# A change to a kernel

A Trainium2 kernel in raw Bass. Each change is traced through the code before it is run; then its result is given, and at the end why.

## The inputs

From the reference program:

~~~python
kernel_name = 'mk_macaron_d1_jaxref_r4_55c593'
_drawn_inputs = setup_inputs
def setup_inputs(seed: int=0):
    np.random.seed(seed)
    _w = jnp.asarray
    def _L0_attn_setup():
        import jax, jax.numpy as jnp
        import numpy as np
        B, L, D = (4, 512, 512)
        E, N, DT, DC = (1024, 16, 128, 4)
        EPS = 1e-05
        key = jax.random.key(seed)
        ks = jax.random.split(key, 12)
        s = lambda k, shape, scale: jax.random.normal(k, shape, jnp.float32) * scale
        return {'x': jax.random.normal(ks[0], (B, L, D), jnp.float32), 'norm_w': jnp.ones((D,), jnp.float32), 'W_skip': s(ks[1], (E, D), 0.02), 'W_in': s(ks[2], (E, D), 0.02), 'conv_w': s(ks[3], (E, 1, DC), 0.1), 'conv_b': jnp.zeros((E,), jnp.float32), 'Wd1': s(ks[4], (DT, E), 0.02), 'Wd2': s(ks[5], (E, DT), 0.02), 'bd2': jnp.zeros((E,), jnp.float32), 'WB': s(ks[6], (N, E), 0.02), 'WC': s(ks[7], (N, E), 0.02), 'A_log': s(ks[8], (E, N), 0.5), 'W_D': jnp.ones((E,), jnp.float32), 'W_out': s(ks[9], (D, E), 0.02)}
    _L0_attn_in = _L0_attn_setup()
    def _L0_ffn_setup():
        import jax, jax.numpy as jnp
        import numpy as np
        def _sparsify_2to4(h):
            B, S, I = h.shape
            g = h.reshape(B, S, I // 4, 4)
            a = jnp.abs(g)
            _, idx = jax.lax.top_k(a, 2)
            pos = jnp.arange(4)
            mask = (pos == idx[..., 0:1]) | (pos == idx[..., 1:2])
            return (g * mask.astype(g.dtype)).reshape(B, S, I)
        key = jax.random.key(seed)
        k1, k2, k3, k4 = jax.random.split(key, 4)
        B, S, H, I = (4, 512, 512, 2048)
        x = jax.random.normal(k1, (B, S, H), dtype=jnp.float32)
        w_gate = jax.random.normal(k2, (H, I), dtype=jnp.float32) / np.sqrt(H)
        w_up = jax.random.normal(k3, (H, I), dtype=jnp.float32) / np.sqrt(H)
        w_down = jax.random.normal(k4, (I, H), dtype=jnp.float32) / np.sqrt(I)
        return {'x': x, 'w_gate': w_gate, 'w_up': w_up, 'w_down': w_down}
    _L0_ffn_in = _L0_ffn_setup()
    _d = {'L0_attn_x': _L0_attn_in['x'], 'L0_attn_norm_w': _L0_attn_in['norm_w'], 'L0_attn_W_skip': _L0_attn_in['W_skip'], 'L0_attn_W_in': _L0_attn_in['W_in'], 'L0_attn_conv_w': _L0_attn_in['conv_w'], 'L0_attn_conv_b': _L0_attn_in['conv_b'], 'L0_attn_Wd1': _L0_attn_in['Wd1'], 'L0_attn_Wd2': _L0_attn_in['Wd2'], 'L0_attn_bd2': _L0_attn_in['bd2'], 'L0_attn_WB': _L0_attn_in['WB'], 'L0_attn_WC': _L0_attn_in['WC'], 'L0_attn_A_log': _L0_attn_in['A_log'], 'L0_attn_W_D': _L0_attn_in['W_D'], 'L0_attn_W_out': _L0_attn_in['W_out'], 'L0_ffn_w_gate': _L0_ffn_in['w_gate'], 'L0_ffn_w_up': _L0_ffn_in['w_up'], 'L0_ffn_w_down': _L0_ffn_in['w_down']}
    _x0 = _d['L0_attn_x']
    _d['L0_attn_x'] = jax.random.normal(jax.random.fold_in(jax.random.key(seed), 1), (8, 512, 512), dtype=_x0.dtype)
    del _x0
    return _d
def setup_inputs(seed=0):
    import zlib
    import numpy as np
    out = dict(_drawn_inputs(seed))
    spreads = {'L0_attn_norm_w': (1.0, 0.2),
     'L0_attn_conv_b': (0.0, 0.1),
     'L0_attn_bd2': (0.0, 0.1),
     'L0_attn_W_D': (1.0, 0.2)}
    factors = {}
    for name, (base, spread) in spreads.items():
        noise = np.random.default_rng([zlib.crc32(name.encode()), seed]).standard_normal(out[name].shape)
        drawn = base * np.exp(spread * noise) if base else spread * noise
        out[name] = jnp.asarray(drawn.astype(out[name].dtype))
    for name, factor in factors.items():
        out[name] = (out[name] * factor).astype(out[name].dtype)
    return out
~~~

## The kernel

This version passes the check below. Parts that the changes do not touch are left out, as marked.

~~~python
import numpy as np
import concourse.bass as bass
from concourse import mybir
from contextlib import ExitStack
B, L, D = 8, 512, 512
E, N, DT, DC = 1024, 16, 128, 4
I = 2048
P = 128
KD = D // P
KE = E // P
HE = KE // 2
CHUNKS = KE // 2
QUADS = I // (4 * P)
STEP = 2 * QUADS
FFN = QUADS * STEP
GROUPS = 2 * N
HALF = N * HE
UNITS = 2 * HALF
RING = 4
BANKS = 2
EXP_LEAD = 1
MAINS = 3
SIDES = 3
SLOTS = 3
RAWS = 8
AHEAD = SLOTS - 1
ROWS = 3
EPS = 1e-05
C_NORM = 0
C_CW = C_NORM + KD
C_CB = C_CW + KE * DC
C_BD = C_CB + KE
C_AL = C_BD + KE
C_WD = C_AL + KE * N
SMALL = C_WD + KE
ORDER = (("G", 0), ("G", 1), ("G", 2), ("G", 3), ("F", 0), ("G", 4), ("F", 1), ("G", 5), ("F", 2), ("G", 6), ("F", 3),
         ("G", 7), ("F", 4), ("F", 5), ("F", 6), ("F", 7))
PRODUCTS = len(ORDER) * FFN
G_HOME = ("g", "r1", "g", "r1", "g", "g", "g", "g")
F_HOME = ("r0", "r1", "r0", "r1", "r0", "r1", "g", "r0")
WIN_TICKS, DOWN_TICKS = (3, 3, 4, 4), (6, 7, 8, 9)
# ... lines 42 to 51 stand in the diff
        for n in range(PRODUCTS):
            self.product_at += [None] * PAUSES.get(n, 0)
            self.tick_of[n] = len(self.product_at)
            self.product_at.append(n)
        self.product_at += [None] * LAST_TICKS
        self.ticks = len(self.product_at)
        self.jobs_at = [[] for _ in range(self.ticks)]
# ... lines 59 to 61 left out
        self.middle = [(a + b) // 2 for a, b in zip(STARTS, STARTS[1:])]
        self.place_projections()
        norms = [(self.tick_of[FFN * i] - LEAD, kind, b, LEAD) for i, (kind, b) in enumerate(ORDER)]
        norms += [(self.norm_m[b], "M", b, LEAD) for b in range(B)]
# ... lines 66 to 68 left out
        self.norms = [(kind, b) for _, kind, b, _ in norms]
        self.norm_of = {key: i for i, key in enumerate(self.norms)}
        self.scale_at = {}
        for i, (tick, kind, b, _) in enumerate(norms):
            self.jobs_at[tick].append(("msum", i))
            self.jobs_at[tick + 1].append(("mean", i))
            self.jobs_at[tick + 3].append(("vsum", i))
            self.jobs_at[tick + 4].append(("var", i))
            self.scale_at[tick + 6] = i
        for s, base in enumerate(self.base):
            for j in range(4):
                self.jobs_at[base + WIN_TICKS[j]].append(("win", s, j))
            for t in range(KD):
                self.jobs_at[base + DOWN_TICKS[t]].append(("down", s, t))
        self.dl_at = {}
# ... lines 84 to 95 stand in the diff
            self.jobs_at[origin + chain["bc"] + 1].append(("fold", b))
            for e in range(HE):
                self.jobs_at[origin + chain["dl"] + (e // 2 if chain is SLOW else 0)].append(("dl", b, e))
                self.jobs_at[STARTS[b] + 8 + e // 2].append(("dl", b, HE + e))
            late = STARTS[b] + 8
            self.first_at[origin + chain["first"]] = (b, 0)
            self.first_at[late + 2] = (b, 1)
# ... lines 103 to 109 stand in the diff
            for t in range(KD):
                self.jobs_at[after + t].append(("out", b, 0, t))
                self.jobs_at[STARTS[b + 1] + 3 + t].append(("out", b, 1, t))
        self.side = [key for jobs in self.jobs_at for key in jobs]
        self.index = {key: k for k, key in enumerate(self.side)}
        self.tick_of_job = {key: tick for tick, jobs in enumerate(self.jobs_at) for key in jobs}
        self.norm_var = {i: self.index["var", i] for i in range(len(norms))}
        self.place_units()
        self.place_weights()
    def rate(self, b):
        return 1 if b else 2
    def place_projections(self):
        busy = [self.tick_of[FFN * i] - LEAD for i in range(len(ORDER))]
        self.norm_m, self.project, self.project_end = [], [], []
        for b in range(B):
            first = self.end_of("G", b)
            if b:
                first = max(first + 4, self.project_end[b - 1] + 4, STARTS[b - 1] - 6)
            while any(abs(first - start) < LEAD for start in busy):
# ... lines 129 to 135 stand in the diff
        vector = {"mean": 2.3, "down": 0.6, "out": 0.7, "win": 0.6, "in": 2.1}
        tensor = {"dt": 6.9, "bc": 1.8, "fold": 0.9, "msum": 0.9, "mean": 0.9, "vsum": 0.9, "var": 0.9, "dl": 0.9, "win": 0.7}
        unit = 1.86
        def other(tick):
            jobs = self.jobs_at[tick - 1]
            cost = sum(vector.get(key[0], 0) for key in jobs)
# ... lines 142 to 146 left out
        def work(tick):
            return 2.8 * (self.product_at[tick] is not None) + sum(tensor.get(key[0], 3.5) for key in self.jobs_at[tick])
        self.units_at = [range(0)] * self.ticks
        done = 0
        for b in range(B):
            for first, end in ((STARTS[b], self.middle[b]), (self.middle[b], STARTS[b + 1])):
                ticks = range(first, end)
# ... lines 154 to 162 left out
                    total += max(0.0, level * work(t) - other(t)) / unit
                    upto = start + min(HALF, int(total + 0.5)) if t < end - 1 else start + HALF
                    self.units_at[t] = range(done, upto)
                    done = upto
        assert done == B * UNITS
        self.tick_of_unit = {u: tick for tick, units in enumerate(self.units_at) for u in units}
# ... lines 169 to 175 stand in the diff
        loads.sort()
        self.mam = [key for _, key, _ in loads]
        self.mam_index = {key: g for g, key in enumerate(self.mam)}
        self.mam_last = [last for _, _, last in loads]
def pair_of(n):
    return 2 * (n // 4) + n % 2
# ... lines 182 to 188 left out
def build(nc, x_in, ffn_w, down_w, mam_w, out_w, wdt_in, wbc_in, wd2_in, small_in, out):
# ... lines 190 to 192 left out
    plan = Plan()
    index = plan.index
    with ctx:
        def sb(name, shape, dt=f32):
            return ctx.enter_context(nc.sbuf_tensor(name, shape, dt))
        def pb(name):
            return ctx.enter_context(nc.psum_tensor(name, [P, L], f32))
        bc_dram = nc.dram_tensor("bc_dram", [2, 2 * N, L], f32).ap()
        x1_dram = nc.dram_tensor("x1_dram", [B, P, KD, L], f32).ap()
        skip_dram = nc.dram_tensor("skip_dram", [B, P, KE, L], f32).ap()
        u_dram = nc.dram_tensor("u_dram", [2, P, KE, L], f32).ap()
        hl_dram = nc.dram_tensor("hl_dram", [QUADS, 4, 2, P, 2, KD, P], f32).ap()
        wunit = [sb(f"wunit{k}", [P, 2, KD, P], r32) for k in range(SLOTS)]
        wdown = [sb(f"wdown{t}", [P, 4, P]) for t in range(KD)]
        wmam = [sb(f"wmam{k}", [P, KE, P]) for k in range(2)]
        wbc = sb("wbc", [P, KE, 2 * N])
        wd2 = sb("wd2", [P, E])
        small = sb("small", [P, SMALL])
        aneg = sb("aneg", [P, KE, N])
        ones = sb("ones", [P, 2 * N])
        pick = sb("pick", [P, P])
        eps = sb("eps", [P, 2])
        res = {name: sb(f"res_{name}", [P, KD, L]) for name in ("g", "r0", "r1")}
        zhi = sb("zhi", [P, KD, L], r32)
        zlo = sb("zlo", [P, KD, L], r32)
        zm = sb("zm", [P, KD, L])
        xm = sb("xm", [P, KD, L])
        h = [sb(f"h{k}", [P, 4, L]) for k in range(2)]
        ab = sb("ab", [P, 4, L])
        cmp = sb("cmp", [P, 6, L], bf16)
        signs = sb("signs", [P, 2, P], bf16)
        fold = sb("fold", [P, 2 * N])
        bcp = sb("bcp", [P, L])
        y = sb("y", [P, KE, L])
        delta = sb("delta", [P, KE, L])
        du = sb("du", [P, KE, L])
        Bb = [sb(f"Bb{k}", [P, L]) for k in range(ROWS)]
        Cb = [sb(f"Cb{k}", [P, L]) for k in range(ROWS)]
        db = [sb(f"db{k}", [P, L]) for k in range(RING)]
        pr = [sb(f"pr{k}", [P, L]) for k in range(RING)]
        cv = [sb(f"cv{k}", [P, L]) for k in range(2)]
        skb = sb("skb", [P, L])
        sq = sb("sq", [P, KD, L])
        parts, rt, rs = sq[:, 0, :], sq[:, 1, :], sq[:, 2, :]
        dts = sb("dts", [P, L])
        raw = [y[:, k, :].rearrange("p (k m) -> p k m", k=KD) for k in range(RAWS)]
        bcs = cv[0][0:2 * N, :]
        halves = (slice(0, HE), slice(HE, KE))
        main = [pb(f"main{k}") for k in range(MAINS)]
        side = [pb(f"side{k}") for k in range(SIDES)]
        decay = [pb(f"decay{k}") for k in range(BANKS)]
        sem = {name: ctx.enter_context(nc.semaphore(name)) for name in (
            "product_ready", "side_ready", "gate_read", "up_read", "part_ready",
            "magnitude_ready", "quad_compared",
            "squares_ready", "quarter_ready", "root_ready", "scaled", "high_part_ready", "normed_ready",
            "decay_ready", "input_ready", "state_ready", "weighted_ready", "sum_ready",
            "conv_begun", "conv_step", "u_ready",
            "first_term_ready", "du_ready", "gated_ready",
            "const_ready", "aneg_ready", "high_ready", "split_ready",
            "params_loaded", "x_loaded_g", "x_loaded_r1", "x1_stored", "m_loaded", "res_loaded_0", "res_loaded_1", "out_stored",
            "skip_stored", "u_stored_0", "u_stored_1", "u_loaded_0", "u_loaded_1", "u_loaded_2",
            "skip_loaded_0", "skip_loaded_1", "bc_stored",
            *(f"side_read_{k}" for k in range(SIDES)),
            *(f"b_loaded_{k}" for k in range(ROWS)), *(f"c_loaded_{k}" for k in range(ROWS)),
            *(f"unit_loaded_{k}" for k in range(SLOTS)), *(f"raw_loaded_{k}" for k in range(RAWS)),
            *(f"split_stored_{k}" for k in range(SLOTS)), *(f"down_loaded_{t}" for t in range(KD)),
            *(f"mam_loaded_{k}" for k in range(2)))}
        PARAMS, CONSTANTS = 3, 17
        block = ctx.enter_context(nc.Block())
        def wait_job(eng, key):
            eng.wait_ge(sem["side_ready"], index[key] + 1)
# ... lines 264 to 269 stand in the diff
        def bank_of(key):
            return side[index[key] % SIDES]
        def read_of(key):
            return sem[f"side_read_{index[key] % SIDES}"]
        def u_stores(b, e):
            return 4 * (b - 1) + e // 2 if b else 0
        def loads_of(home, kind, b):
            return sum(G_HOME[j] == home for j in range(b + 1))
        @block.sync
        def _(sp):
            def weights_at(n):
                s, q = divmod(n % FFN, STEP)
                return s, pair_of(q), is_up(q)
            def load_unit(n):
                sp.dma_start(wunit[n % SLOTS][:].bitcast(f32), hl_dram[weights_at(n)]).then_inc(sem[f"unit_loaded_{n % SLOTS}"], 16)
            def load_raw(n):
                sp.dma_start(raw[n % RAWS], ffn_w[weights_at(n)]).then_inc(sem[f"raw_loaded_{n % RAWS}"], 16)
            def store_split(n):
                sp.wait_ge(sem["split_ready"], n + 1)
                sp.dma_start(hl_dram[weights_at(n)], wunit[n % SLOTS][:].bitcast(f32)).then_inc(sem[f"split_stored_{n % SLOTS}"], 16)
            def load_down(s, t):
# ... lines 291 to 297 stand in the diff
                sp.dma_start(res[home][:], x_in[b]).then_inc(sem[f"x_loaded_{home}"], 16)
            def load_res(b):
                sp.dma_start(res[F_HOME[b]][:], x1_dram[b]).then_inc(sem[f"res_loaded_{b % 2}"], 16)
            def stored_x1(b):
                sp.wait_ge(sem["x1_stored"], 16 * (b + 1))
            for dst, src in ((small[:], small_in), (wbc[:], wbc_in), (wd2[:], wd2_in)):
                sp.dma_start(dst, src).then_inc(sem["params_loaded"], 16)
# ... lines 305 to 314 left out
            for tick in range(plan.ticks):
                n = plan.product_at[tick]
                jobs = plan.jobs_at[tick - 1] if tick else []
                for key in plan.jobs_at[tick - 2] if tick > 1 else []:
                    if key[0] == "skip":
                        wait_read(sp, key)
                        sp.dma_start(skip_dram[key[1]][:, key[2], :], skb[:]).then_inc(sem["skip_stored"], 16)
                    if key[0] == "fold":
                        wait_read(sp, key)
                        sp.dma_start(bc_dram[key[1] % 2], bcs).then_inc(sem["bc_stored"], 16)
                for key in plan.jobs_at[tick - 5] if tick > 4 else []:
                    if key[0] == "in" and key[1]:
                        b, e = key[1:]
                        sp.wait_ge(sem["u_ready"], KE * b + e + 1)
                        sp.dma_start(u_dram[b % 2][:, e, :], cv[e % 2][:]).then_inc(sem[f"u_stored_{e % 2}"], 16)
                if n is not None:
                    if n < FFN and n + RAWS - 2 < FFN:
                        if n >= 2:
                            sp.wait_ge(sem["split_ready"], n - 1)
                        load_raw(n + RAWS - 2)
                    if n + 2 < FFN:
                        store_split(n + 2)
                    if FFN <= n + AHEAD < PRODUCTS:
                        k = (n + AHEAD) % SLOTS
# ... lines 339 to 346 left out
                for g in range(len(plan.mam) - 2):
# ... lines 348 to 350 left out
                for b in range(B):
                    g_end = plan.end_of("G", b)
                    f_end = plan.end_of("F", b)
                    if tick == g_end:
                        for t in (KD - 2, KD - 1):
                            wait_read(sp, ("down", 4 * plan.ffn_of["G", b] + 3, t))
                        sp.dma_start(x1_dram[b], res[G_HOME[b]][:]).then_inc(sem["x1_stored"], 16)
# ... lines 358 to 371 left out
                    if tick == f_end:
                        for t in (KD - 2, KD - 1):
                            wait_read(sp, ("down", 4 * plan.ffn_of["F", b] + 3, t))
                        sp.dma_start(out[b], res[F_HOME[b]][:]).then_inc(sem["out_stored"], 16)
                    if tick == f_end + 2 and b < 5 and F_HOME[b] == F_HOME[b + (3 if b == 4 else 2)]:
                        sp.wait_ge(sem["out_stored"], 16 * (b + 1))
                        load_res(b + (3 if b == 4 else 2))
                    if b and tick == max(plan.project_end[b - 1] + 2, plan.end_of("G", b) + 2):
                        wait_job(sp, ("skip", b - 1, KE - 1))
                        stored_x1(b)
                        sp.dma_start(xm[:], x1_dram[b]).then_inc(sem["m_loaded"], 16)
                for b in range(B):
                    if tick == plan.middle[b] + 1:
                        sp.wait_ge(sem["skip_stored"], 16 * KE * (b + 1))
                        sp.wait_ge(sem["decay_ready"], UNITS * b + HALF)
                        sp.dma_start(delta[:, halves[0], :], skip_dram[b][:, halves[0], :]).then_inc(sem["skip_loaded_0"], 16)
                    if tick == STARTS[b + 1] + 1:
                        sp.wait_ge(sem["decay_ready"], UNITS * (b + 1))
                        sp.dma_start(delta[:, halves[1], :], skip_dram[b][:, halves[1], :]).then_inc(sem["skip_loaded_1"], 16)
                        if b + 1 < B:
                            sp.wait_ge(sem["input_ready"], UNITS * (b + 1))
                            sp.dma_start(du[:, halves[1], :], u_dram[(b + 1) % 2][:, halves[1], :]).then_inc(sem["u_loaded_2"], 16)
                    if b + 1 < B and tick == max(plan.out_at[b, 0] + KD, plan.tick_of_job["in", b + 1, KE - 1] + 6):
                        for k in range(2):
                            sp.wait_ge(sem[f"u_stored_{k}"], 16 * 4 * (b + 1))
                        sp.wait_ge(sem["input_ready"], UNITS * b + HALF)
                        sp.dma_start(du[:, halves[0], :], u_dram[(b + 1) % 2][:, halves[0], :]).then_inc(sem["u_loaded_0"], 16)
                        wait_job(sp, ("out", b, 0, KD - 1))
                        sp.dma_start(y[:, halves[0], :], u_dram[(b + 1) % 2][:, halves[1], :]).then_inc(sem["u_loaded_1"], 16)
            for name, count in (("out_stored", B), ("x1_stored", B), ("skip_stored", B * KE), ("u_stored_0", 4 * (B - 1)),
                                ("u_stored_1", 4 * (B - 1)), ("bc_stored", B)):
                sp.wait_ge(sem[name], 16 * count)
        @block.tensor
        def _(pe):
            def product(n):
                i = n // FFN
                if n >= MAINS:
                    pe.wait_ge(sem["up_read" if is_up(n - MAINS) else "gate_read"], pair_of(n - MAINS) + 1)
                if i == 0:
                    pe.wait_ge(sem["split_ready"], n + 1)
# ... lines 412 to 421 left out
            def side_bank(key):
                k = index[key]
                if k >= SIDES:
                    pe.wait_ge(sem[f"side_read_{k % SIDES}"], k // SIDES)
                return side[k % SIDES]
            def quarters(key, x):
                bank = side_bank(key)
                for k in range(KD):
                    mm = nc.tensor.matmul(bank[2 * N * k:2 * N * (k + 1), :], ones[:], x[:, k, :], start=True, stop=True)
                    mm.then_inc(sem["quarter_ready" if k < KD - 1 else "side_ready"], 1)
            def sum_x(key):
                kind, b = plan.norms[key[1]]
                if kind == "G":
                    pe.wait_ge(sem[f"x_loaded_{G_HOME[b]}"], 16 * loads_of(G_HOME[b], kind, b))
                if kind == "F":
                    for t in (KD - 2, KD - 1):
                        wait_read(pe, ("out", b, 1, t))
                if kind == "M":
# ... lines 440 to 444 left out
                quarters(key, {"G": res[G_HOME[b]], "F": res[F_HOME[b]], "M": xm if b else res["g"]}[kind])
# ... lines 446 to 448 left out
            def total(key):
                bank = side_bank(key)
                wait_read(pe, ({"mean": "msum", "var": "vsum"}[key[0]], key[1]))
                nc.tensor.matmul(bank[:], pick[:], parts, start=True, stop=True).then_inc(sem["side_ready"], 1)
            def wins(key):
                _, s, j = key
                bank = side_bank(key)
                if j == 0:
                    pe.wait_ge(sem["quad_compared"], s + 1)
                for k, (c, sign) in enumerate((((0, 0), (1, 0), (2, 0)), ((0, 1), (3, 0), (4, 0)),
                                               ((1, 0), (3, 0), (5, 1)), ((2, 0), (4, 0), (5, 0)))[j]):
                    mm = nc.tensor.matmul(bank[:], signs[:, sign, :], cmp[:, c, :], start=(k == 0), stop=(k == 2))
                mm.then_inc(sem["side_ready"], 1)
            def down(key):
                _, s, t = key
                bank = side_bank(key)
# ... lines 465 to 468 left out
                for j in range(4):
                    mm = nc.tensor.matmul(bank[:], wdown[t][:, j, :], h[s % 2][:, j, :], start=(j == 0), stop=(j == 3))
                mm.then_inc(sem["side_ready"], 1)
            def weights(key):
                g = plan.mam_index[key]
                pe.wait_ge(sem[f"mam_loaded_{g % 2}"], 16 * (g // 2 + 1))
                return wmam[g % 2]
# ... lines 476 to 485 stand in the diff
            def project_out(key):
                _, b, half, t = key
                bank = side_bank(key)
                for c in range(2):
                    w = weights(("out", b, 2 * half + c))
                    for odd in range(2):
                        e = HE * half + 2 * c + odd
                        pe.wait_ge(sem["gated_ready"], KE * b + e + 1)
                        mm = nc.tensor.matmul(bank[:], w[:, odd * KD + t, :], y[:, e, :], start=(c + odd == 0), stop=(c + odd == 2))
                mm.then_inc(sem["side_ready"], 1)
            def u_of(b, e):
                return y[:, e - HE, :] if b and e >= HE else du[:, e, :]
            def wait_u(b, e):
                if b == 0:
                    pe.wait_ge(sem["u_ready"], e + 1)
                elif e % HE == 0:
                    pe.wait_ge(sem[f"u_loaded_{e // HE}"], 16 * b)
            def dt_low(key):
                b = key[1]
                bank = side_bank(key)
                w = weights(("dt", b))
                for e in range(KE):
                    wait_u(b, e)
                    mm = nc.tensor.matmul(bank[:], w[:, e, :], u_of(b, e), start=(e == 0), stop=(e == KE - 1))
                mm.then_inc(sem["side_ready"], 1)
            def b_and_c(key):
                b = key[1]
                bank = side_bank(key)
                for e in range(KE):
                    rows = slice(2 * N * (e % 4), 2 * N * (e % 4 + 1))
                    mm = nc.tensor.matmul(bank[rows, :], wbc[:, e, :], u_of(b, e), start=(e < 4), stop=(e >= 4))
                    if KE - 4 <= e < KE - 1:
                        mm.then_inc(sem["part_ready"], 1)
                mm.then_inc(sem["side_ready"], 1)
            def fold_parts(key):
                bank = side_bank(key)
                wait_read(pe, ("bc", key[1]))
                nc.tensor.matmul(bank[0:2 * N, :], fold[:], bcp[:], start=True, stop=True).then_inc(sem["side_ready"], 1)
            def dt_high(key):
                _, b, e = key
                bank = side_bank(key)
                wait_read(pe, ("dt", b))
                nc.tensor.matmul(bank[:], wd2[:, e * P:(e + 1) * P], dts[:], start=True, stop=True).then_inc(sem["side_ready"], 1)
            def run_side(key):
                kind = key[0]
                if kind == "msum":
                    sum_x(key)
                elif kind == "vsum":
                    sum_squares(key)
                elif kind in ("mean", "var"):
                    total(key)
                elif kind == "win":
                    wins(key)
                elif kind == "down":
                    down(key)
                elif kind in ("in", "skip"):
                    project(key)
                elif kind == "out":
                    project_out(key)
                elif kind == "dt":
                    dt_low(key)
                elif kind == "bc":
                    b_and_c(key)
                elif kind == "fold":
# ... lines 550 to 554 left out
            for tick in range(plan.ticks):
# ... lines 556 to 559 left out
                for key in plan.jobs_at[tick]:
# ... lines 561 to 564 left out
        def _(act):
# ... lines 566 to 578 left out
            def upto(end):
                for u in range(units_done[0], max(units_done[0], min(end + EXP_LEAD, B * UNITS) if end else 0)):
                    unit(u)
                    units_done[0] = u + 1
            def load_rows(m):
                if m >= B * GROUPS:
                    return
                b, n = m // GROUPS, m % N
                if m % GROUPS < 2:
                    act.wait_ge(sem["bc_stored"], 16 * (b + 1))
                act.dma_start(Bb[m % ROWS][:], bc_dram[b % 2][n:n + 1, :].broadcast_to([P, L])).then_inc(sem[f"b_loaded_{m % ROWS}"], 16)
                act.dma_start(Cb[m % ROWS][:], bc_dram[b % 2][N + n:N + n + 1, :].broadcast_to([P, L])).then_inc(sem[f"c_loaded_{m % ROWS}"], 16)
            def silu(pair):
# ... lines 592 to 595 left out
                nc.scalar.activation(h[s % 2][:, j, :], main[gate_of(pair) % MAINS][:], ACT.Silu).then_inc(sem["gate_read"], 1)
# ... lines 597 to 614 left out
            def copy_quarters(key):
                kind, i = key
                wait_job(act, key)
                act.wait_ge(sem["quarter_ready"], (KD - 1) * (2 * i + (kind == "vsum") + 1))
                if kind == "msum" and i:
                    act.wait_ge(sem["scaled"], i)
                nc.scalar.activation(parts, bank_of(key)[:], ACT.Copy).then_inc(read_of(key), 1)
# ... lines 622 to 624 left out
            def root(key):
                i = key[1]
                double = plan.norms[i][0] == "M"
                wait_job(act, key)
                nc.scalar.activation(rt, bank_of(key)[:], ACT.Ln, bias=eps[:, 1:2] if double else eps[:, 0:1],
                                     scale=1.0 + EPS if double else 1.0).then_inc(read_of(key), 1)
                wait_read(act, key)
                nc.scalar.activation(rs, rt, ACT.Exp, scale=-0.5).then_inc(sem["root_ready"], 1)
            def first_tap(key):
                _, b, e = key
                wait_job(act, key)
                if u_stores(b, e):
# ... lines 637 to 650 stand in the diff
                if KE * b + e:
                    act.wait_ge(sem["skip_stored"], 16 * (KE * b + e))
                nc.scalar.activation(skb[:], bank_of(key)[:], ACT.Silu).then_inc(read_of(key), 1)
            def copy_dt(key):
                wait_job(act, key)
                nc.scalar.activation(dts[:], bank_of(key)[:], ACT.Copy).then_inc(read_of(key), 1)
            def copy_parts(key):
# ... lines 658 to 662 left out
                nc.scalar.activation(bcp[:], bank_of(key)[:], ACT.Copy).then_inc(read_of(key), 1)
            def copy_bc(key):
                wait_job(act, key)
                nc.scalar.activation(bcs, bank_of(key)[0:2 * N, :], ACT.Copy).then_inc(read_of(key), 1)
            def copy_delta(key):
                _, b, e = key
                wait_job(act, key)
                if b and e % HE == 0:
                    act.wait_ge(sem["gated_ready"], KE * (b - 1) + e + HE)
                nc.scalar.activation(delta[:, e, :], bank_of(key)[:], ACT.Softplus,
                                     bias=small[:, C_BD + e:C_BD + e + 1]).then_inc(read_of(key), 1)
            def first_terms(b, half):
                if half == 0:
                    wait_job(act, ("bc", b))
                elif b:
                    wait_job(act, ("out", b - 1, 1, KD - 1))
                    act.wait_ge(sem["u_loaded_2"], 16 * b)
                if b == 0:
                    act.wait_ge(sem["split_ready"], FFN)
                for e in range(HE * half, HE * half + HE):
                    nc.scalar.activation(y[:, e, :], du[:, e, :], ACT.Identity,
                                         scale=small[:, C_WD + e:C_WD + e + 1]).then_inc(sem["first_term_ready"], 1)
            act.wait_ge(sem["params_loaded"], 16 * PARAMS)
            act.wait_ge(sem["const_ready"], CONSTANTS)
            nc.scalar.activation(aneg[:], small[:, C_AL:C_AL + KE * N].rearrange("p (e n) -> p e n", n=N),
# ... lines 688 to 693 left out
            last = None
            for tick in range(plan.ticks):
# ... lines 696 to 698 left out
                jobs = plan.jobs_at[tick - 1] if tick else []
                if tick == STARTS[0]:
# ... lines 701 to 706 left out
                if last is not None and is_up(last):
                    magnitude(pair_of(last))
                last = done
# ... lines 710 to 717 left out
                for key in jobs:
                    if key[0] == "in":
                        first_tap(key)
                    if key[0] == "skip":
                        silu_skip(key)
                    if key[0] == "dt":
                        copy_dt(key)
                    if key[0] == "bc":
                        copy_parts(key)
                    if key[0] == "fold":
                        copy_bc(key)
                    if key[0] == "dl":
                        copy_delta(key)
                for b in range(B):
                    back = 4 if b else 2
                    for key in plan.jobs_at[tick - back] if tick >= back else []:
                        if key[0] == "in" and key[1] == b:
                            silu_u(b, key[2])
                upto(share(units, 2, 4).stop)
                for key in jobs:
                    if key[0] == "mean":
                        squares(key[1])
                    if key[0] == "var":
                        root(key)
                if tick in plan.first_at:
                    first_terms(*plan.first_at[tick])
                upto(share(units, 3, 4).stop)
        @block.vector
        def _(dve):
            def centre(key):
                kind, b = plan.norms[key[1]]
                x = {"G": res[G_HOME[b]], "F": res[F_HOME[b]], "M": xm if b else res["g"]}[kind]
                wait_job(dve, key)
                if kind == "M" and b:
                    dve.wait_ge(sem["m_loaded"], 16 * b)
                nc.vector.tensor_tensor((xm if kind == "M" else zm)[:], x[:],
                                        bank_of(key)[:].unsqueeze(1).broadcast_to([P, KD, L]), ALU.subtract).then_inc(read_of(key), 1)
            def scale(i):
                dve.wait_ge(sem["root_ready"], i + 1)
                if plan.norms[i][0] == "M":
                    for k in range(KD):
                        ins = nc.vector.scalar_tensor_tensor(xm[:, k, :], xm[:, k, :], small[:, C_NORM + k:C_NORM + k + 1],
                                                             rs, ALU.mult, ALU.mult)
                    ins.then_inc(sem["scaled"], 1)
                else:
                    nc.vector.tensor_tensor(zm[:], zm[:], rs.unsqueeze(1).broadcast_to([P, KD, L]), ALU.mult).then_inc(sem["scaled"], 1)
# ... lines 764 to 777 left out
            def compare_with(s, i):
                m, first = 3 - i, (0, 3, 5)[i]
# ... lines 780 to 783 left out
                ins = nc.vector.tensor_tensor(cmp[:, first:first + m, :], ab[:, i:i + 1, :].broadcast_to([P, m, L]),
# ... lines 785 to 787 left out
            def select(key):
# ... lines 789 to 791 left out
                nc.vector.scalar_tensor_tensor(h[s % 2][:, j, :], bank_of(key)[:], least, h[s % 2][:, j, :], op,
                                               ALU.mult).then_inc(read_of(key), 1)
            def add_down(key):
                _, s, t = key
                kind, b = ORDER[s // QUADS]
                x = res[(G_HOME if kind == "G" else F_HOME)[b]]
# ... lines 798 to 800 left out
                nc.vector.scalar_tensor_tensor(x[:, t, :], bank_of(key)[:], 0.5, x[:, t, :], ALU.mult, ALU.add).then_inc(read_of(key), 1)
            def add_out(key):
# ... lines 803 to 809 left out
                nc.vector.tensor_tensor(x[:, t, :], bank_of(key)[:], x[:, t, :], ALU.add).then_inc(read_of(key), 1)
# ... lines 811 to 824 left out
                for u in units:
                    if u > units.start:
                        times_c(u - 1)
                    scan(u)
            def finish(units):
                if units:
# ... lines 831 to 837 stand in the diff
                    dve.wait_ge(sem["conv_step"], (DC - 2) * (KE * b + e) + k)
                ins = nc.vector.scalar_tensor_tensor(c[:, shift:], bank[:, 0:L - shift], small[:, C_CW + e * DC + k:C_CW + e * DC + k + 1],
                                                     c[:, shift:], ALU.mult, ALU.add)
                ins.then_inc(read_of(key) if k == DC - 2 else sem["conv_step"], 1)
            def gate(b, half):
                dve.wait_ge(sem["sum_ready"], UNITS * b + HALF * (half + 1))
# ... lines 844 to 846 left out
            def delta_times_u(b, half):
# ... lines 848 to 850 left out
                nc.vector.tensor_tensor(du[:, es, :], delta[:, es, :], du[:, es, :], ALU.mult).then_inc(sem["du_ready"], 1)
# ... lines 852 to 855 left out
            for tick in range(plan.ticks):
# ... lines 857 to 859 left out
                jobs = plan.jobs_at[tick - 1] if tick else []
# ... lines 861 to 889 left out
                if tick - 2 in plan.base:
                    compare_with(plan.base.index(tick - 2), 0)
                    compare_with(plan.base.index(tick - 2), 1)
# ... lines 893 to 900 left out
                if tick - 2 in plan.base:
                    compare_with(plan.base.index(tick - 2), 2)
                finish(share(units, 3, 4))
        @block.gpsimd
        def _(pool):
            def scan_input(u):
# ... lines 907 to 915 left out
                nc.gpsimd.tensor_tensor(db[u % RING][:], du[:, e, :], Bb[m % ROWS][:], ALU.mult).then_inc(sem["input_ready"], 1)
# ... lines 917 to 944 left out
            for tick in range(plan.ticks):
# ... lines 946 to 949 left out
                if tick == STARTS[B] - 1:
                    for u in range(B * UNITS - RING, B * UNITS):
                        sum_states(u)
def _tiles(v):
    return v.reshape(-1, P).T
def kernel(L0_attn_x, L0_attn_norm_w, L0_attn_W_skip, L0_attn_W_in, L0_attn_conv_w, L0_attn_conv_b, L0_attn_Wd1,
           L0_attn_Wd2, L0_attn_bd2, L0_attn_WB, L0_attn_WC, L0_attn_A_log, L0_attn_W_D, L0_attn_W_out,
           L0_ffn_w_gate, L0_ffn_w_up, L0_ffn_w_down):
    import concourse.bacc as bacc
    from concourse.bass_utils import run_bass_kernel_spmd
    a = np.asarray
    x = a(L0_attn_x).transpose(0, 2, 1).reshape(B, KD, P, L).transpose(0, 2, 1, 3)
# ... lines 962 to 969 stand in the diff
    per_e = lambda v: a(v).reshape(KE, P, -1).transpose(1, 0, 2).reshape(P, -1)
    small = np.concatenate([_tiles(a(L0_attn_norm_w)), per_e(L0_attn_conv_w), _tiles(a(L0_attn_conv_b)),
                            _tiles(a(L0_attn_bd2)), per_e(L0_attn_A_log), _tiles(a(L0_attn_W_D))], axis=1)
    arrays = {"x_in": x, "ffn_w": ffn, "down_w": down, "mam_w": mam, "out_w": outer, "wdt_in": over_e(L0_attn_Wd1), "wbc_in": wbc,
              "wd2_in": a(L0_attn_Wd2).T, "small_in": small}
    arrays = {k: np.ascontiguousarray(v) for k, v in arrays.items()}
    nc = bacc.Bacc("TRN2", target_bir_lowering=False, num_devices=1, dynamic_dma_scratch_size=512)
    args = {k: nc.dram_tensor(k + "_dram", v.shape, mybir.dt.from_np(v.dtype), kind="ExternalInput").ap()
            for k, v in arrays.items()}
    out = nc.dram_tensor("out_dram", (B, P, KD, L), mybir.dt.float32, kind="ExternalOutput").ap()
# ... lines 980 to 982 left out
    return np.ascontiguousarray(got.transpose(0, 2, 1, 3).reshape(B, D, L).transpose(0, 2, 1))
~~~

## The check

Each version is built for the chip and then run in the instruction-level simulator with its race detector on. The run must end, and the outputs must be finite and agree with the reference within bounds. A version can fail by a data race, a semaphore race, a deadlock, NaN or inf, wrong values, a read of memory that it has not written, or a refusal by the build. The simulator fills memory that was never written with NaN and refuses most reads of bytes that still belong to an earlier tile.

## Change 1, to the kernel above

~~~diff
--- before.py
+++ after.py
@@ -42,10 +42,10 @@
 PAUSES = {0: 9, 47: 8, 480: 25}
 LAST_TICKS = 12
 LEAD = 8
-STARTS = (72, 130, 193, 249, 305, 359, 404, 448, 507)
+STARTS = (68, 130, 193, 249, 305, 359, 404, 448, 507)
 SLOW = {"dt": 6, "bc": 6, "dl": 8, "first": 10, "du": 11}
 FAST = {"dt": 4, "bc": 4, "dl": 5, "first": 6, "du": 7}
-AT_START = {"dt": 10, "bc": 10, "dl": 11, "first": 12, "du": 13}
+AT_START = {"dt": 6, "bc": 6, "dl": 7, "first": 8, "du": 9}
 class Plan:
     def __init__(self):
         self.product_at, self.tick_of = [], {}
@@ -84,12 +84,13 @@
         self.first_at, self.du_at = {}, {}
         self.gate_at, self.out_at = {}, {}
         for b in range(B):
-            for j in range(2 * KE):
-                self.jobs_at[self.project[b] + j // self.rate(b)].append((("in", "skip")[j % 2], b, j // 2))
+            for e in range(KE):
+                self.jobs_at[self.project[b] + e // self.rate(b)].append(("in", b, e))
+                self.jobs_at[self.project_end[b] - KE + 1 + e].append(("skip", b, e))
             if b == 0:
                 origin, chain = self.project[0], AT_START
             else:
-                origin = max(self.middle[b - 1] + 3, self.project_end[b] + 1)
+                origin = max(self.middle[b - 1] + 3, self.project_end[b] - KE + 1)
                 chain = FAST if b == B - 1 else SLOW
             self.jobs_at[origin + chain["dt"]].append(("dt", b))
             self.jobs_at[origin + chain["bc"]].append(("bc", b))
@@ -103,7 +104,7 @@
             self.du_at[origin + chain["du"]] = (b, 0)
             self.du_at[late + 3] = (b, 1)
             assert origin + chain["du"] < STARTS[b], b
-            after = max(self.middle[b] + 3, self.project_end[b + 1] + 1) if b < B - 1 else self.middle[b] + 3
+            after = max(self.middle[b] + 3, self.project_end[b + 1] - KE + 1) if b < B - 1 else self.middle[b] + 3
             self.gate_at[self.middle[b] + 2] = (b, 0)
             self.gate_at[STARTS[b + 1] + 2] = (b, 1)
             self.out_at[b, 0], self.out_at[b, 1] = after, STARTS[b + 1] + 3
@@ -129,7 +130,7 @@
                 first += 1
             self.norm_m.append(first)
             self.project.append(max(first + 7, STARTS[b - 1] + 7) if b else first + 7)
-            self.project_end.append(self.project[b] + (2 * KE - 1) // self.rate(b))
+            self.project_end.append(self.project[b] + KE // self.rate(b) + KE - 1)
     def end_of(self, kind, b):
         return self.base[QUADS * self.ffn_of[kind, b] + QUADS - 1] + DOWN_TICKS[-1] + 1
     def place_units(self):
@@ -169,7 +170,8 @@
     def place_weights(self):
         loads = []
         for b in range(B):
-            loads += [(self.project[b] + 2 * e // self.rate(b), ("mam", b, e), ("skip", b, e)) for e in range(KE)]
+            for kind in ("in", "skip"):
+                loads += [(self.tick_of_job[kind, b, e], (kind, b, e // 2), (kind, b, e + 1)) for e in range(0, KE, 2)]
             loads.append((self.tick_of_job["dt", b], ("dt", b), ("dt", b)))
             for half in range(2):
                 loads += [(self.out_at[b, half] + 0.1 * c, ("out", b, 2 * half + c), ("out", b, half, KD - 1)) for c in range(2)]
@@ -264,6 +266,8 @@
         def wait_read(eng, key):
             k = index[key]
             eng.wait_ge(sem[f"side_read_{k % SIDES}"], k // SIDES + 1)
+        def conv_of(b, e):
+            return cv[e % 2][:] if b else du[:, e, :]
         def wait_delta(eng, b, half):
             for e in range(HE * half, HE * half + HE):
                 wait_read(eng, ("dl", b, e))
@@ -291,7 +295,7 @@
                 sp.dma_start(wdown[t][:], down_w[s % QUADS, t]).then_inc(sem[f"down_loaded_{t}"], 16)
             def load_mam(g):
                 kind, b, *c = plan.mam[g]
-                src = wdt_in if kind == "dt" else (mam_w if kind == "mam" else out_w)[c[0]]
+                src = wdt_in if kind == "dt" else out_w[c[0]] if kind == "out" else mam_w[("in", "skip").index(kind), c[0]]
                 sp.dma_start(wmam[g % 2][:], src).then_inc(sem[f"mam_loaded_{g % 2}"], 16)
             def load_x(b):
                 home = G_HOME[b]
@@ -476,10 +480,10 @@
             def project(key):
                 kind, b, e = key
                 bank = side_bank(key)
-                w = weights(("mam", b, e))
+                w = weights((kind, b, e // 2))
                 if kind == "in" and e == 0:
                     pe.wait_ge(sem["scaled"], plan.norm_of["M", b] + 1)
-                part = 0 if kind == "in" else KD
+                part = KD * (e % 2)
                 for k in range(KD):
                     mm = nc.tensor.matmul(bank[:], w[:, part + k, :], xm[:, k, :], start=(k == 0), stop=(k == KD - 1))
                 mm.then_inc(sem["side_ready"], 1)
@@ -637,14 +641,12 @@
                     act.wait_ge(sem[f"u_stored_{e % 2}"], 16 * u_stores(b, e))
                 if e == 0 and b:
                     act.wait_ge(sem["bc_stored"], 16 * b)
-                if b == 0 and e >= 2:
-                    act.wait_ge(sem["u_ready"], e - 1)
                 tap = C_CW + e * DC + DC - 1
-                nc.scalar.activation(cv[e % 2][:], bank_of(key)[:], ACT.Identity, bias=small[:, C_CB + e:C_CB + e + 1],
+                nc.scalar.activation(conv_of(b, e), bank_of(key)[:], ACT.Identity, bias=small[:, C_CB + e:C_CB + e + 1],
                                      scale=small[:, tap:tap + 1]).then_inc(sem["conv_begun"], 1)
             def silu_u(b, e):
                 wait_read(act, ("in", b, e))
-                nc.scalar.activation(cv[e % 2][:] if b else du[:, e, :], cv[e % 2][:], ACT.Silu).then_inc(sem["u_ready"], 1)
+                nc.scalar.activation(conv_of(b, e), conv_of(b, e), ACT.Silu).then_inc(sem["u_ready"], 1)
             def silu_skip(key):
                 _, b, e = key
                 wait_job(act, key)
@@ -831,7 +833,7 @@
                     times_c(units[-1])
             def shifted_tap(key, k):
                 _, b, e = key
-                c, bank, shift = cv[e % 2], bank_of(key), DC - 1 - k
+                c, bank, shift = conv_of(b, e), bank_of(key), DC - 1 - k
                 if k == 0:
                     dve.wait_ge(sem["conv_begun"], KE * b + e + 1)
                 else:
@@ -962,8 +964,8 @@
     cols = lambda v: a(v).reshape(KD, P, QUADS, P, 4).transpose(2, 4, 1, 0, 3)
     ffn = np.stack([cols(L0_ffn_w_gate), cols(L0_ffn_w_up)], axis=2)
     down = a(L0_ffn_w_down).reshape(QUADS, P, 4, KD, P).transpose(0, 3, 1, 2, 4)
-    inner = lambda v: a(v).reshape(KE, P, KD, P).transpose(0, 3, 2, 1)
-    mam = np.concatenate([inner(L0_attn_W_in), inner(L0_attn_W_skip)], axis=2)
+    inner = lambda v: a(v).reshape(KE // 2, 2, P, KD, P).transpose(0, 4, 1, 3, 2).reshape(KE // 2, P, KE, P)
+    mam = np.stack([inner(L0_attn_W_in), inner(L0_attn_W_skip)])
     outer = a(L0_attn_W_out).reshape(KD, P, CHUNKS, 2, P).transpose(2, 4, 3, 0, 1).reshape(CHUNKS, P, 2 * KD, P)
     over_e = lambda v: a(v).T.reshape(KE, P, -1).transpose(1, 0, 2)
     wbc = over_e(np.concatenate([a(L0_attn_WB), a(L0_attn_WC)]))
~~~

### Trace

1. The hunks, in order.
 - Constants: `STARTS[0]` 72 to 68; `AT_START` dt/bc 10 to 6, dl 11 to 7, first 12 to 8, du 13 to 9.
 - Job placement: all `in` jobs first, then `skip` jobs at `project_end[b] - KE + 1 + e`; `origin` moves from `project_end + 1` to `project_end - KE + 1`.
 - `after` (ticks of the half-0 `out` jobs) moves in the same way.
 - `project_end` formula.
 - `place_weights`: chunks keyed `(kind, b, e // 2)`, used by e and e+1; buffers `wmam[0..1]`, semaphores `mam_loaded_0/1`.
 - New `conv_of`: `du[:, e, :]` for b=0, else `cv[e % 2]`.
 - `load_mam` source and `project` weight part.
 - `first_tap` loses the `u_ready` wait; `silu_u` and `shifted_tap` use `conv_of`.
 - Host layout of `mam`.

2. Ticks. FFN = 32. With the pauses, tick_of[31] = 40 and tick_of[63] = 80. The line that sets `base` is left out; take base as the quad's last product tick plus d. Then end_of("G",0) = 40 + d + 10 and project[0] = 57 + d. The assert in the passing code needed 57 + d + 13 < 72, so d ≤ 1. The new one needs 57 + d + 9 < 68, again d ≤ 1. With d = 1, project[0] = 58, `in` runs at 58..61, project_end = 58 + 4 + 7 = 69, and `skip` runs at 62..69. The assert holds, 67 < 68.

3. Does the removed `u_ready` wait expose a buffer? It protected `cv[e % 2]` from reuse two channels later. For b=0 each e now has its own row of `du`, so no reuse exists. The chain per row is ACT tap (`conv_begun`), DVE taps (`wait_ge(conv_begun)`, then `conv_step`), the last DVE tap incrementing `read_of(key)`, and ACT `silu_u` after `wait_read(act, ("in", b, e))`. Each link waits. `du` has no alias with `raw`, which lives in `y`.

4. For b=1, e=0, `cv[0]` may hold `bcs`; `bc_stored` ≥ 16 guards it. For e=1, `cv[1]` has no earlier writer. For e ≥ 2, `u_stored` guards. `first_terms(0, 0)` reads `du` after `wait_job(("bc", 0))`, and that job waited for every `u_ready`. This place closes.

5. Host layout: `inner` gives [chunk, input partition, (odd, k), output], so chunk e//2 holds channel e in columns KD*(e%2)..+KD. `part = KD * (e % 2)` matches, and `mam_w[0 or 1, c]` selects in or skip with shape [P, KE, P], that of `wmam`. Closed.

6. Weight loads at b=0. Sorted: in0@58, in1@59, in2@60, in3@61, sk0@62, dt@64, sk1@64 ("dt" sorts before "skip"), sk2@66, sk3@68. Two slots, so entry g+2 replaces entry g. sk1 replaces sk0, whose last use is skip1 at 63; sk2 replaces dt, used at 64; sk3 replaces sk1, last used at 65 and needed at 68. dt replaces in3. Every earlier user is finished in PE order before the replacement is needed, so this batch works.

7. Now batch 1, where the `out` loads meet the skips. end_of("G",1) = 80 + 1 + 10 = 91. `first` = max(95, 69 + 4, 68 - 6) = 95. Busy starts 73 and 105 are 22 and 10 away, both at least LEAD = 8, so norm_m[1] = 95. project[1] = max(102, 75) = 102. `in` runs at 102..109, project_end = 102 + 8 + 7 = 117, and `skip` runs at 110..117.

8. out_at[0,0]: middle[0] = (68 + 130)//2 = 99, so after = max(102, 117 - 8 + 1) = 110, exactly the first skip tick. The old line gave 118, after the last skip. Jobs out(0,0,0..3) now stand at 110..113 beside skip(1,0..3).

9. Does the load order still suit two slots? The entries are (110.0, ("out",0,0)), (110.1, ("out",0,1)), (110, ("skip",1,0)), (112, ("skip",1,1)). On the tie at 110 the key decides, and "out" sorts before "skip". The order is out chunk 0 = g, skip chunk 0 = g+1, out chunk 1 = g+2, skip chunk 1 = g+3. Out chunks 0 and 1 therefore share the slot g % 2.

10. What does `project_out` need? In each single job it runs `for c in range(2): w = weights(("out", b, 2 * half + c))`, one `mam_loaded` wait per chunk. Job out(0,0,0) waits for chunk 0 at 16*(g//2 + 1), then for chunk 1 at 16*(g//2 + 2) on the same semaphore. The second value needs the load of g+2 into the slot chunk 0 holds. `mam_last[g]` is ("out",0,0,KD-1), the job at tick 113.

11. The loop body at lines 348 to 350 is left out. Its range `len(plan.mam) - 2` and the recorded `mam_last` fit a load of g+2 after the last use of g. Under that reading SP waits for out(0,0,3), which stands behind out(0,0,0) in the TensorE stream, while out(0,0,0) waits for the load. That is a closed cycle. A load issued without that wait would overwrite chunk 0 while jobs t=1..3 still read it.

12. Is the collision dependent on d? Both the skip start and `after` equal project[1] + 8, and 102 is well below it, so the tie stays for nearby d. In the unchanged code the two out loads were adjacent at 118 and 118.1, with the last projection load earlier and dt at 124, so they got different slots.

13. Other places: origin for b=1 is 110 and du falls at 121 < 130, so the build's assert passes. The `xm` reload waits for the last skip job. In `silu_skip`, `skip_stored` for e-1 is issued by SP in the tick where ACT needs it, with no dependence on later ACT work.

14. Weighing: the conv-in-place edit, the layout and batch 0 close. The certain fault is the interleaving of a skip chunk between the two out chunks of batch 0. TensorE should stop at out(0,0,0) on every schedule, with SP waiting for out(0,0,3). The forecast is a deadlock.

Verdict before the run: it deadlocks (chance of passing: 5 in 100).

### Result

The version deadlocked.

~~~text
DeadlockException: Deadlock detected!
simulate(): machine quiescent with 28 timeline(s) still parked — deadlock:
  core 0 I-15426: parked on SemWait { wait: SyncWait { sync_type: semaphore, id: 137, ant_name: Some("u_stored_0"), wait_mode: sem_ge_imm, wait_value: Some(16), wait_reg: None }, receive_overhead_ns: 8 }
  core 0 I-20868: parked on SemWait { wait: SyncWait { sync_type: semaphore, id: 118, ant_name: Some("conv_begun"), wait_mode: sem_ge_imm, wait_value: Some(11), wait_reg: None }, receive_overhead_ns: 7 }
  core 0 I-30067: parked on SemWait { wait: SyncWait { sync_type: semaphore, id: 116, ant_name: Some("weighted_ready"), wait_mode: sem_ge_imm, wait_value: Some(74), wait_reg: None }, receive_overhead_ns: 8 }
  core 0 I-4278: parked on SemWait { wait: SyncWait { sync_type: semaphore, id: 146, ant_name: Some("side_read_1"), wait_mode: sem_ge_imm, wait_value: Some(43), wait_reg: None }, receive_overhead_ns: 29 }
[cut]
~~~

## Trying a fix

ACT's u_stored_0 >= 16 belongs to first_tap("in", 1, 2); DVE's conv_begun >= 11 is 8 + 2 + 1, its tap. The change puts this job at project[1] + 2, so ACT reaches it one tick before silu_u(1, 0), which uses tick - 4. SP stores channel 0 at tick - 5 and needs u_ready >= 9 from that silu_u: ACT waits for its own later work. The weighted_ready and side_read_1 waits likely follow; the rest is cut. One channel a tick needs four cv buffers; here each gets its own store semaphore. Step 9's order is a second slip: outputs and skips need three weight chunks at once in two slots. Moving `after` past the skips delays the u_loaded_1 that dt needs, so `origin` must follow.

~~~diff
--- before.py
+++ after.py
@@ -18,4 +18,5 @@
 UNITS = 2 * HALF
 RING = 4
+CONVS = 4
 BANKS = 2
 EXP_LEAD = 1
@@ -91,5 +92,5 @@
                 origin, chain = self.project[0], AT_START
             else:
-                origin = max(self.middle[b - 1] + 3, self.project_end[b] - KE + 1)
+                origin = max(self.middle[b - 1] + 3, self.project_end[b] + 1)
                 chain = FAST if b == B - 1 else SLOW
             self.jobs_at[origin + chain["dt"]].append(("dt", b))
@@ -105,5 +106,5 @@
             self.du_at[late + 3] = (b, 1)
             assert origin + chain["du"] < STARTS[b], b
-            after = max(self.middle[b] + 3, self.project_end[b + 1] - KE + 1) if b < B - 1 else self.middle[b] + 3
+            after = max(self.middle[b] + 3, self.project_end[b + 1] + 1) if b < B - 1 else self.middle[b] + 3
             self.gate_at[self.middle[b] + 2] = (b, 0)
             self.gate_at[STARTS[b + 1] + 2] = (b, 1)
@@ -233,5 +234,5 @@
         db = [sb(f"db{k}", [P, L]) for k in range(RING)]
         pr = [sb(f"pr{k}", [P, L]) for k in range(RING)]
-        cv = [sb(f"cv{k}", [P, L]) for k in range(2)]
+        cv = [sb(f"cv{k}", [P, L]) for k in range(CONVS)]
         skb = sb("skb", [P, L])
         sq = sb("sq", [P, KD, L])
@@ -253,5 +254,6 @@
             "const_ready", "aneg_ready", "high_ready", "split_ready",
             "params_loaded", "x_loaded_g", "x_loaded_r1", "x1_stored", "m_loaded", "res_loaded_0", "res_loaded_1", "out_stored",
-            "skip_stored", "u_stored_0", "u_stored_1", "u_loaded_0", "u_loaded_1", "u_loaded_2",
+            "skip_stored", "u_loaded_0", "u_loaded_1", "u_loaded_2",
+            *(f"u_stored_{k}" for k in range(CONVS)),
             "skip_loaded_0", "skip_loaded_1", "bc_stored",
             *(f"side_read_{k}" for k in range(SIDES)),
@@ -268,5 +270,5 @@
             eng.wait_ge(sem[f"side_read_{k % SIDES}"], k // SIDES + 1)
         def conv_of(b, e):
-            return cv[e % 2][:] if b else du[:, e, :]
+            return cv[e % CONVS][:] if b else du[:, e, :]
         def wait_delta(eng, b, half):
             for e in range(HE * half, HE * half + HE):
@@ -277,5 +279,5 @@
             return sem[f"side_read_{index[key] % SIDES}"]
         def u_stores(b, e):
-            return 4 * (b - 1) + e // 2 if b else 0
+            return KE // CONVS * (b - 1) + e // CONVS if b else 0
         def loads_of(home, kind, b):
             return sum(G_HOME[j] == home for j in range(b + 1))
@@ -331,5 +333,5 @@
                         b, e = key[1:]
                         sp.wait_ge(sem["u_ready"], KE * b + e + 1)
-                        sp.dma_start(u_dram[b % 2][:, e, :], cv[e % 2][:]).then_inc(sem[f"u_stored_{e % 2}"], 16)
+                        sp.dma_start(u_dram[b % 2][:, e, :], cv[e % CONVS][:]).then_inc(sem[f"u_stored_{e % CONVS}"], 16)
                 if n is not None:
                     if n < FFN and n + RAWS - 2 < FFN:
@@ -397,12 +399,12 @@
                             sp.dma_start(du[:, halves[1], :], u_dram[(b + 1) % 2][:, halves[1], :]).then_inc(sem["u_loaded_2"], 16)
                     if b + 1 < B and tick == max(plan.out_at[b, 0] + KD, plan.tick_of_job["in", b + 1, KE - 1] + 6):
-                        for k in range(2):
-                            sp.wait_ge(sem[f"u_stored_{k}"], 16 * 4 * (b + 1))
+                        for k in range(CONVS):
+                            sp.wait_ge(sem[f"u_stored_{k}"], 16 * (KE // CONVS) * (b + 1))
                         sp.wait_ge(sem["input_ready"], UNITS * b + HALF)
                         sp.dma_start(du[:, halves[0], :], u_dram[(b + 1) % 2][:, halves[0], :]).then_inc(sem["u_loaded_0"], 16)
                         wait_job(sp, ("out", b, 0, KD - 1))
                         sp.dma_start(y[:, halves[0], :], u_dram[(b + 1) % 2][:, halves[1], :]).then_inc(sem["u_loaded_1"], 16)
-            for name, count in (("out_stored", B), ("x1_stored", B), ("skip_stored", B * KE), ("u_stored_0", 4 * (B - 1)),
-                                ("u_stored_1", 4 * (B - 1)), ("bc_stored", B)):
+            for name, count in (("out_stored", B), ("x1_stored", B), ("skip_stored", B * KE), ("bc_stored", B),
+                                *((f"u_stored_{k}", KE // CONVS * (B - 1)) for k in range(CONVS))):
                 sp.wait_ge(sem[name], 16 * count)
         @block.tensor
@@ -639,5 +641,5 @@
                 wait_job(act, key)
                 if u_stores(b, e):
-                    act.wait_ge(sem[f"u_stored_{e % 2}"], 16 * u_stores(b, e))
+                    act.wait_ge(sem[f"u_stored_{e % CONVS}"], 16 * u_stores(b, e))
                 if e == 0 and b:
                     act.wait_ge(sem["bc_stored"], 16 * b)
~~~

Channel e + 4 is tapped at project + e + 5, after ACT's silu_u(e) and in the tick of SP's store, so the self-wait is gone. Each buffer gets two stores a batch. Outputs again follow all skips. Two buffers add 4 KiB, for about 219.5 KiB of 224 per partition. The remaining risks are that space, the left-out DVE tap placement and the left-out weight-load lines; the later batches keep their old project_end, which weighs for a pass. Chance of passing: 74 in 100.

The patched version passed the check.

The pass confirms that no wait cycle, race or space shortage is left in the simulated run; the patched version was not run on a chip. The patch cures the fault. That one channel a tick needs four cv buffers holds only with the silu at tick - 4 and the store at tick - 5. It gives up overlapping the later blocks' skips with outputs and the dt chain. The `origin` and `after` hunks were not tested alone.

## Why change 1 failed

A wait on an in-order engine must not stand before an instruction on that engine which its release depends on. This comes from the order of waits in the code and from the Trainium skill, whose PSUM page calls ScalarE's queue strict FIFO. Before the change `in` jobs of blocks b ≥ 1 came every second tick, so in(1,2) had its tap at T+5, after the silu of in(1,0) at T+4, with T the tick of in(1,0). A chip would hang too.

The trace in hindsight. The forecast was right, but by a wrong cause. Step 4 passed over the deciding line: "For e ≥ 2, `u_stored` guards" holds for the data, but the wait for in(1,2) cannot be met. Its clause that the bc job "waited for every `u_ready`" is false as well: `b_and_c` has no such wait, and `dt_low`, which stands before it on TensorE, makes those waits. The reads of `du` stay ordered.

Step 14's "TensorE should stop at out(0,0,0) on every schedule" is false: by the trace's numbers ACT stops at tick 105, before tick 110.

The chunk order of steps 8 to 12 recounts correctly, but its load guard is left out, as step 11 says. No run reached that second fault. By the trace's numbers the patched version lacks it for block 1: the skips stay at 110 to 117 and the outputs move to 118 to 121.

To carry over. When a change makes jobs come more often, recompute for each buffer ring the tick of the reuse wait against the ticks of the instructions that satisfy it. A wait on an in-order engine must not precede, on that engine, an instruction its own release depends on.
